# A change to a kernel

A Trainium2 kernel in Tile for eight cores. Each change is traced through the code before it is run; then its result is given, and at the end why.

## The inputs

From the reference program:

~~~python
kernel_name = 'mk_xattn_ffn_d1_seqx_r4_397407'
~~~

The reference program's inputs, by name, type and shape, before any split over the cores:

~~~text
x: bfloat16 [4, 512, 256]
ctx_1024: bfloat16 [4, 512, 256]
mask_BxS2_ff1: bfloat16 [4, 512]
L0_xattn_wq: bfloat16 [256, 256]
L0_xattn_wk: bfloat16 [256, 256]
L0_xattn_wv: bfloat16 [256, 256]
L0_xattn_ln_gamma: bfloat16 [256]
L0_xattn_ln_beta: bfloat16 [256]
L0_xattn_dense_w: bfloat16 [256, 256]
L0_xattn_dense_b: bfloat16 [256]
L0_ffn_gate_w: bfloat16 [8, 256]
L0_ffn_w1: bfloat16 [8, 1024, 256]
L0_ffn_w2: bfloat16 [8, 256, 1024]
~~~

## The kernel

This version passes the check below.

~~~python
import numpy as np
import ml_dtypes
from concourse import mybir, bass
AF = mybir.ActivationFunctionType
OP = mybir.AluOpType
BF = mybir.dt.bfloat16
F32 = mybir.dt.float32
ALL = [list(range(8))]
AX = mybir.AxisListType
CAP = 96
NU = CAP // 16
TH = CAP
TH0 = 64
def input_shard_spec():
    b = ("core_a", "core_b")
    return {
        "ctx_1024": (b, "hbm", None),
        "mask_BxS2_ff1": (b, "hbm"),
    }
def _consts():
    p = np.arange(128)
    blk = (p[:, None] // 16 == p[None, :] // 16).astype(np.float32)
    tri = (p[:, None] < p[None, :]).astype(np.float32)
    iota8 = np.broadcast_to(np.arange(8)[None, :], (128, 8))
    blkq = ((p[:, None] % 32) // 16 == np.arange(32)[None, :] // 16).astype(np.float32)
    iota_ce = np.broadcast_to(np.repeat(np.arange(1, CAP + 1), 8)[None, :], (128, 8 * CAP))
    iota_ce = np.where(iota_ce > TH, -1, iota_ce)
    a, g, m = p // 32, (p // 4) % 8, p % 4
    perm = np.zeros((128, 128))
    perm[p, g * 16 + a * 4 + m] = 1
    return np.concatenate([blkq, iota8, blk, tri, perm, iota_ce], axis=1).astype(ml_dtypes.bfloat16)
NC1 = 32 + 8 + 3 * 128
def kernel(tc, ins, outs):
    nc = tc.nc
    V, S, G, T, SP = nc.vector, nc.scalar, nc.gpsimd, nc.tensor, nc.sync
    x, ctx, msk = ins["x"], ins["ctx_1024"], ins["mask_BxS2_ff1"]
    wq, wk, wv = ins["L0_xattn_wq"], ins["L0_xattn_wk"], ins["L0_xattn_wv"]
    gam, bet = ins["L0_xattn_ln_gamma"], ins["L0_xattn_ln_beta"]
    dw, db = ins["L0_xattn_dense_w"], ins["L0_xattn_dense_b"]
    gw, w1, w2 = ins["L0_ffn_gate_w"], ins["L0_ffn_w1"], ins["L0_ffn_w2"]
    out = outs[0]
    cd = nc.inline_tensor(_consts(), name="ktable")
    S.preload_act_table_set("natural_log_exp_and_others")
    def rsqrt(out_ap, in_ap, eps, scale=1.0):
        S.activation(out=out_ap, in_=in_ap, func=AF.Ln, scale=scale, bias=eps)
        S.activation(out=out_ap, in_=out_ap, func=AF.Exp, scale=-0.5)
    with (
        tc.sbuf_pool(name="sb", bufs=1) as sb,
        tc.tile_pool(name="wk2", bufs=2) as wp,
        tc.psum_pool(name="ps", bufs=1) as ps,
        tc.manual_schedule(),
    ):
        def tp():
            return ps.tile([128, 1024], BF, name="tp", tag="tp", bufs=2)
        def mm():
            return ps.tile([128, 512], F32, name="mm", tag="mm", bufs=4)
        def sm():
            return ps.tile([128, 512], F32, name="sm", tag="sm", bufs=1)
        cst = sb.tile([128, NC1 + 8 * CAP], BF, name="cst")
        ones = sb.tile([128, 128], BF, name="ones")
        ident_t = sb.tile([128, 128], BF, name="ident")
        full0 = sb.tile([128, 1], BF, name="full0")
        pa = sb.tile([128, 128], BF, name="pa")
        pb = sb.tile([128, 128], BF, name="pb")
        warm = sb.tile([128, 512], BF, name="warm")
        ctx_s = sb.tile([128, 2, 256], BF, name="ctx_s")
        x_s = sb.tile([128, 2, 256], BF, name="x_s")
        x_r = sb.tile([128, 2, 256], BF, name="x_r")
        wk_s = sb.tile([128, 2, 256], BF, name="wk_s")
        wv_s = sb.tile([128, 2, 256], BF, name="wv_s")
        wq_s = sb.tile([128, 2, 256], BF, name="wq_s")
        dw_s = sb.tile([128, 2, 256], BF, name="dw_s")
        w1_s = sb.tile([128, 8, 256], BF, name="w1_s")
        w2_s = sb.tile([128, 2, 1024], BF, name="w2_s")
        gw_s = sb.tile([8, 256], BF, name="gw_s")
        msk_s = sb.tile([128, 2], BF, name="msk_s")
        gb = sb.tile([128, 2, 256], BF, name="gb")
        db_s = sb.tile([1, 256], BF, name="db_s")
        KVx = sb.tile([128, 4, 2, 128], BF, name="KVx")
        ident = ident_t[:]
        def keep_warm(n):
            p = ps.tile([128, 512], F32, name="wt", tag="wt", bufs=1)
            for _ in range(n):
                T.matmul(p[:], lhsT=warm[:, 0:128], rhs=warm[:], start=True, stop=True)
        pid = SP.partition_id()
        S.dma_start(out=ctx_s[:], in_=ctx[0, :, :].rearrange("(p j) d -> p j d", j=2))
        S.dma_start(out=wk_s[:], in_=wk[:, :].rearrange("(k p) n -> p k n", p=128))
        S.dma_start(out=wv_s[:], in_=wv[:, :].rearrange("(k p) n -> p k n", p=128))
        xv = x[:, :, :].flatten_outer_dims().rearrange("(s k c i) d -> s c k i d", s=2, k=8, c=8)
        for s_ in range(2):
            SP.dma_start(out=x_s[:, s_, :], in_=xv[s_, pid, :, :, :])
        SP.dma_start(out=wq_s[:], in_=wq[:, :].rearrange("(k p) n -> p k n", p=128))
        SP.dma_start(out=dw_s[:], in_=dw[:, :].rearrange("(k p) n -> p k n", p=128))
        SP.dma_start(out=gw_s[:], in_=gw[:, :])
        SP.dma_start(out=db_s[:], in_=db[:].unsqueeze(0))
        SP.dma_start(out=x_r[:], in_=x[:, :, :].flatten_outer_dims().rearrange("(t p c) d -> c p t d", t=2, c=8)[pid, :, :, :])
        SP.dma_start(out=w1_s[:], in_=w1[pid, :, :].rearrange("(t p) d -> p t d", p=128))
        SP.dma_start(out=w2_s[:], in_=w2[pid, :, :].rearrange("(t p) f -> p t f", p=128))
        V.memset(ones[:], 1.0)
        V.memset(warm[:], 0.0)
        V.memset(full0[:], TH / TH0)
        V.memset(pb[:], -1.0 / 256)
        G.affine_select(out=ident, in_=ones[:], pattern=[[-1, 128]], compare_op=OP.is_equal, fill=0.0, base=0, channel_multiplier=1)
        G.memset(KVx[:], 0.0)
        G.dma_start(out=msk_s[:], in_=msk[0, :].rearrange("(p j) -> p j", j=2))
        G.dma_start(out=gb[:, 0, :], in_=gam[:].partition_broadcast(128))
        G.dma_start(out=gb[:, 1, :], in_=bet[:].partition_broadcast(128))
        G.dma_start(out=cst[:, 0:NC1], in_=cd[:, 0:NC1])
        G.dma_start(out=cst[:, NC1:NC1 + 8 * CAP], in_=cd[:, NC1:NC1 + 8 * CAP])
        V.tensor_tensor(out=pa[:], in0=ident, in1=pb[:], op=OP.add)
        blkq = cst[:, 0:32]
        iota8 = cst[:, 32:40]
        blk = cst[:, 40:168]
        tri = cst[:, 168:296]
        perm = cst[:, 296:424]
        iota_ce = cst[:, NC1:NC1 + 8 * CAP]
        keep_warm(5)
        ctxT = sb.tile([128, 2, 256], BF, name="ctxT")
        for k in range(2):
            p = tp()
            for j in range(2):
                T.transpose(p[:, j * 128:(j + 1) * 128], ctx_s[:, j, k * 128:(k + 1) * 128], ident)
            (V.tensor_copy if k else S.copy)(out=ctxT[:, k, :], in_=p[:, 0:256])
        keep_warm(1)
        em = sb.tile([128, 2], F32, name="em")
        em2 = sb.tile([128, 2], F32, name="em2")
        kp = sb.tile([128, 2, 256], BF, name="kp")
        vv = sb.tile([128, 2, 2, 130], BF, name="vv")
        gq = sb.tile([128, 2, 2, 32], BF, name="gq")
        e2x = sb.tile([128, 2], F32, name="e2x")
        mx_x = sb.tile([128, 2], F32, name="mx_x")
        epx = sb.tile([128, 2], F32, name="epx")
        G.tensor_copy(out=em[:], in_=msk_s[:])
        G.tensor_tensor(out=em2[:], in0=em[:], in1=em[:], op=OP.mult)
        for j in range(2):
            G.tensor_copy(out=vv[:, j, :, 128:129], in_=em[:, j:j + 1].unsqueeze(1).broadcast_to([128, 2, 1]))
            G.tensor_copy(out=vv[:, j, :, 129:130], in_=em2[:, j:j + 1].unsqueeze(1).broadcast_to([128, 2, 1]))
        for q in range(4):
            r = slice(q * 32, (q + 1) * 32)
            G.tensor_tensor(
                out=gq[r, :, :, :].rearrange("p g i n -> p (g i) n"),
                in0=gb[r, :, :].rearrange("p g (i n) -> p (g i) n", i=2)[:, :, q * 32:(q + 1) * 32],
                in1=blkq[r, :].unsqueeze(1).broadcast_to([32, 4, 32]), op=OP.mult)
        xb = sb.tile([128, 2, 256], BF, name="xb")
        st = sb.tile([128, 2, 2, 6], F32, name="stk")
        mv = sb.tile([128, 2, 2, 2], F32, name="mvk")
        rr = sb.tile([128, 2, 2], F32, name="rrk")
        nm = sb.tile([128, 2, 2], F32, name="nmk")
        kts = [sb.tile([128, 256], BF, name=f"kt{j}") for j in range(2)]
        def project(w, j):
            p = mm()
            for k in range(2):
                T.matmul(p[:, 0:256], lhsT=ctxT[:, k, j * 128:(j + 1) * 128], rhs=(wk_s, wv_s)[w][:, k, :], start=(k == 0), stop=(k == 1))
            V.bn_stats(out=st[:, w, j, :], in_=p[:, 0:256])
            V.bn_aggr(out=mv[:, w, j, :], in_=st[:, w, j, :])
            return p
        w1T = sb.tile([128, 2, 1024], BF, name="w1T")
        w2T = sb.tile([128, 8, 256], BF, name="w2T")
        def w_transposes(n):
            p = ps.tile([128, 1024], BF, name="wt", tag="mm", bufs=4)
            for t in range(8):
                src = w1_s[:, t, n * 128:(n + 1) * 128] if n < 2 else w2_s[:, t % 2, ((n - 2) * 4 + t // 2) * 128:((n - 2) * 4 + t // 2 + 1) * 128]
                T.transpose(p[:, t * 128:(t + 1) * 128], src, ident)
            return p
        def w_evac(p, n, h, E):
            dst = (w1T[:, n, :] if n < 2 else w2T[:, (n - 2) * 4:(n - 1) * 4, :].rearrange("p t d -> p (t d)"))[:, h * 512:(h + 1) * 512]
            (S.copy if E is S else E.tensor_copy)(out=dst, in_=p[:, h * 512:(h + 1) * 512])
        gpf = sb.tile([128, 2, 2], F32, name="gpf")
        stq = sb.tile([128, 2, 6], F32, name="stq")
        mvq = sb.tile([128, 2, 2], F32, name="mvq")
        rsq = sb.tile([128, 2], F32, name="rsq")
        nmq = sb.tile([128, 2], F32, name="nmq")
        qn = [sb.tile([128, 256], BF, name=f"qn{t}") for t in range(2)]
        rd = sb.tile([128, 2], F32, name="rd")
        dwc = sb.tile([128, 2, 512], BF, name="dwc")
        dbc = sb.tile([1, 512], BF, name="dbc")
        gc = sb.tile([8, 256], BF, name="gc")
        rg = sb.tile([8, 1], F32, name="rg")
        rb = sb.tile([1, 1], F32, name="rb")
        gT = sb.tile([128, 2, 8], BF, name="gT")
        junk8 = sb.tile([8, 256], BF, name="junk8")
        xT = sb.tile([128, 2, 256], BF, name="xT")
        wq_c = sb.tile([128, 2, 256], BF, name="wq_c")
        pk = [project(0, j) for j in range(2)]
        px = tp()
        for k in range(2):
            for s_ in range(2):
                T.transpose(px[:, (k * 2 + s_) * 128:(k * 2 + s_ + 1) * 128], x_s[:, s_, k * 128:(k + 1) * 128], ident)
        for s_ in range(2):
            junk = wp.tile([128, 256], BF, name="junk")
            S.activation(out=junk[:], in_=x_s[:, s_, :], func=AF.Square, scale=1e-3 / 16, accum_out=e2x[:, s_:s_ + 1])
        pv = [project(1, j) for j in range(2)]
        rsqrt(rr[:, 0, :], mv[:, 0, :, 1], 1e-6)
        S.copy(out=xT[:].rearrange("p k t -> p (k t)"), in_=px[:, 0:512])
        wqp = ps.tile([128, 512], F32, name="wqp", tag="tp", bufs=2)
        for i in range(2):
            for k in range(2):
                T.matmul(wqp[:, i * 256:(i + 1) * 256], lhsT=(pa if i == k else pb)[:], rhs=wq_s[:, k, :], start=(k == 0), stop=(k == 1))
        V.scalar_tensor_tensor(out=nm[:, 0, :], in0=mv[:, 0, :, 0], scalar=-1.0, in1=rr[:, 0, :], op0=OP.mult, op1=OP.mult)
        S.activation(out=kts[0][:], in_=pk[0][:, 0:256], func=AF.Identity, scale=rr[:, 0, 0:1], bias=nm[:, 0, 0:1])
        V.tensor_scalar(out=kts[1][:], in0=pk[1][:, 0:256], scalar1=rr[:, 0, 1:2], scalar2=nm[:, 0, 1:2], op0=OP.mult, op1=OP.add)
        gps = ps.tile([128, 512], F32, name="gps", tag="wt", bufs=1)
        for s_ in range(2):
            for k in range(2):
                T.matmul(gps[:, 4 + s_:5 + s_], lhsT=xT[:, k, s_ * 128:(s_ + 1) * 128], rhs=pb[:, 0:1], start=(k == 0), stop=(k == 1))
        for g in range(2):
            for i in range(2):
                T.matmul(gps[:, g * 2 + i:g * 2 + i + 1], lhsT=gb[0:1, g, i * 128:(i + 1) * 128], rhs=ones[0:1, 0:1], start=True, stop=True)
        S.activation(out=rr[:, 1, :], in_=mv[:, 1, :, 1], func=AF.Ln, bias=1e-6)
        S.activation(out=mx_x[:], in_=gps[:, 4:6], func=AF.Copy, scale=1e-3)
        S.copy(out=gpf[:, 0, :], in_=gps[:, 0:2])
        S.activation(out=gpf[:, 1, :], in_=gps[:, 2:4], func=AF.Copy, bias=1e-6)
        S.activation(out=rr[:, 1, :], in_=rr[:, 1, :], func=AF.Exp, scale=-0.5)
        G.tensor_tensor(out=mx_x[:], in0=mx_x[:], in1=mx_x[:], op=OP.mult)
        G.tensor_tensor(out=epx[:], in0=e2x[:], in1=mx_x[:], op=OP.subtract)
        G.tensor_scalar(out=epx[:], in0=epx[:], scalar1=0.0, scalar2=1e-11, op0=OP.max, op1=OP.add)
        S.copy(out=wq_c[:].rearrange("p k t -> p (k t)"), in_=wqp[:])
        qps = [sm(), ps.tile([128, 512], F32, name="qps1", tag="tp", bufs=2)]
        for s_ in range(2):
            for k in range(2):
                T.matmul(qps[s_][:, 0:256], lhsT=xT[:, k, s_ * 128:(s_ + 1) * 128], rhs=wq_c[:, k, :], start=(k == 0), stop=(k == 1))
        V.tensor_tensor(out=kts[1][:], in0=kts[1][:], in1=gb[:, 0, :], op=OP.mult)
        V.tensor_tensor(out=kts[0][:], in0=kts[0][:], in1=gb[:, 0, :], op=OP.mult)
        V.tensor_tensor(out=rr[:, 1, :], in0=rr[:, 1, :], in1=em2[:], op=OP.mult)
        V.tensor_tensor(out=kts[0][:], in0=kts[0][:], in1=gb[:, 1, :], op=OP.add)
        V.scalar_tensor_tensor(out=nm[:, 1, :], in0=mv[:, 1, :, 0], scalar=-1.0, in1=rr[:, 1, :], op0=OP.mult, op1=OP.mult)
        V.tensor_tensor(out=kts[1][:], in0=kts[1][:], in1=gb[:, 1, :], op=OP.add)
        for j in range(2):
            V.tensor_scalar(out=kp[:, j, :], in0=kts[j][:], scalar1=0.0, scalar2=1e-6, op0=OP.max, op1=OP.add)
        for j in range(2):
            S.activation(out=vv[:, j, :, 0:128], in_=pv[j][:, 0:256].rearrange("p (i n) -> p i n", i=2), func=AF.Identity, scale=rr[:, 1, j:j + 1], bias=nm[:, 1, j:j + 1])
        for s_ in range(2):
            V.bn_stats(out=stq[:, s_, :], in_=qps[s_][:, 0:256])
        for s_ in range(2):
            V.bn_aggr(out=mvq[:, s_, :], in_=stq[:, s_, :])
        kvp = mm()
        for j in range(2):
            for i in range(2):
                T.matmul(kvp[:, i * 130:(i + 1) * 130], lhsT=kp[:, j, i * 128:(i + 1) * 128], rhs=vv[:, j, i, :], start=(j == 0 and i == 0), stop=(j == 1), skip_group_check=True)
        kvv = kvp[:, 0:260].rearrange("p (i n) -> p i n", i=2)
        kvt = sb.tile([128, 2, 32], F32, name="kvt")
        kvb = sb.tile([128, 2, 34], BF, name="kvb")
        for s_ in range(2):
            S.activation(out=rsq[:, s_:s_ + 1], in_=mvq[:, s_, 1:2], func=AF.Ln, bias=epx[:, s_:s_ + 1])
        S.activation(out=rsq[:], in_=rsq[:], func=AF.Exp, scale=-0.5)
        for q in range(4):
            r = slice(q * 32, (q + 1) * 32)
            V.tensor_tensor(out=kvt[r, :, :], in0=kvv[r, :, q * 32:(q + 1) * 32], in1=gq[r, 0, :, :], op=OP.mult)
        V.tensor_copy(out=kvb[:, :, 32:34], in_=kvv[:, :, 128:130])
        V.scalar_tensor_tensor(out=nmq[:], in0=mvq[:, :, 0], scalar=-1.0, in1=rsq[:], op0=OP.mult, op1=OP.mult)
        for i in range(2):
            V.scalar_tensor_tensor(out=kvb[:, i, 0:32], in0=gq[:, 1, i, :], scalar=kvv[:, i, 129:130], in1=kvt[:, i, :], op0=OP.mult, op1=OP.add)
        ekv = sb.tile([128, 8, 68], BF, name="ekv")
        with tc.collective(replica_groups=ALL, shared_outs=[ekv[:]], sems=1) as cc:
            cc.remote_dma_broadcast_einops(ekv[:], kvb[:].rearrange("p i n -> p (i n)"), remote_sem=cc.sems[0], repeat="R p f -> S p R f")
            cc.wait_inc(cc.sems[0], 16, acquire=[ekv[:]])
        S.activation(out=qn[0][:], in_=qps[0][:, 0:256], func=AF.Identity, scale=rsq[:, 0:1], bias=nmq[:, 0:1])
        V.tensor_scalar(out=qn[1][:], in0=qps[1][:, 0:256], scalar1=rsq[:, 1:2], scalar2=nmq[:, 1:2], op0=OP.mult, op1=OP.add)
        wt0 = w_transposes(0)
        w_evac(wt0, 0, 0, V)
        w_evac(wt0, 0, 1, V)
        pq = [tp(), tp()]
        for s_ in range(2):
            for i in range(2):
                T.transpose(pq[i][:, s_ * 128:(s_ + 1) * 128], qn[s_][:, i * 128:(i + 1) * 128], ident)
        zq = [sb.tile([128, 16, 4, 4], BF, name=f"zq{i}") for i in range(2)]
        q1 = sb.tile([128, 16, 4, 2, 4], BF, name="q1")
        for i in range(2):
            zo, zi = zq[i][:].rearrange("p a b m -> p b m a"), pq[i][:, 0:256].rearrange("p (b m a) -> p b m a", b=4, m=4)
            if i:
                V.tensor_scalar(out=zo, in0=zi, scalar1=gpf[:, 0, i:i + 1], scalar2=gpf[:, 1, i:i + 1], op0=OP.mult, op1=OP.add)
            else:
                S.activation(out=zo, in_=zi, func=AF.Identity, scale=gpf[:, 0, i:i + 1], bias=gpf[:, 1, i:i + 1])
        wt1 = w_transposes(1)
        wt2 = w_transposes(2)
        for i in (1, 0):
            V.tensor_scalar(out=q1[:].rearrange("p a b h m -> p h (a b) m")[:, i, :, :], in0=zq[i][:].rearrange("p a b m -> p (a b) m"), scalar1=1e-6, scalar2=None, op0=OP.max)
        ek = ekv[:].rearrange("p (b s) (i n) -> p b s i n", b=4, i=2)
        kss = sb.tile([128, 4, 2], F32, name="kss")
        qs = sb.tile([128, 16, 32], BF, name="qs")
        denp = [sm(), ps.tile([128, 512], F32, name="den1", tag="tp", bufs=2)]
        nump = mm()
        den = sb.tile([128, 512], F32, name="den")
        att = sb.tile([128, 512], BF, name="att")
        attr = sb.tile([128, 2, 16, 16], BF, name="attr")
        attT = sb.tile([128, 2, 2, 128], BF, name="attT")
        for k in range(2):
            junk = wp.tile([128, 256], BF, name="junk")
            S.activation(out=junk[:], in_=dw_s[:, k, :], func=AF.Copy, scale=1.0 / 256, accum_out=rd[:, k:k + 1])
        S.activation(out=junk8[:], in_=gw_s[:], func=AF.Copy, scale=1.0 / 256, accum_out=rg[:])
        S.activation(out=junk8[0:1, :], in_=db_s[:], func=AF.Copy, scale=1.0 / 256, accum_out=rb[:])
        V.tensor_tensor(out=kss[:], in0=ek[:, :, 0, :, 32], in1=ek[:, :, 1, :, 32], op=OP.add)
        for h in range(2):
            V.tensor_tensor(
                out=qs[:, h * 8:(h + 1) * 8, :].rearrange("p a (g m) -> p a g m", m=4),
                in0=q1[:, h * 8:(h + 1) * 8].rearrange("p a b h m -> p a (b h) m"),
                in1=kss[:].rearrange("p b h -> p (b h)").unsqueeze(1).unsqueeze(3).broadcast_to([128, 8, 8, 4]), op=OP.mult)
        for q in range(4):
            r = slice(q * 32, (q + 1) * 32)
            (G if q >= 2 else V).tensor_tensor(out=KVx[r, :, :, q * 32:(q + 1) * 32], in0=ek[r, :, 0, :, 0:32], in1=ek[r, :, 1, :, 0:32], op=OP.add)
        for k in range(2):
            G.tensor_scalar(out=dwc[:, k, 0:256], in0=dw_s[:, k, :], scalar1=rd[:, k:k + 1], scalar2=None, op0=OP.subtract)
        G.tensor_tensor(out=dwc[:, :, 256:512], in0=dwc[:, :, 0:256], in1=gb[:, 0, :].unsqueeze(1).broadcast_to([128, 2, 256]), op=OP.mult)
        G.tensor_tensor(out=xb[:], in0=x_r[:], in1=gb[:, 1, :].unsqueeze(1).broadcast_to([128, 2, 256]), op=OP.add)
        for h in range(2):
            T.matmul(denp[h][:, 0:256], lhsT=blk, rhs=qs[:, h * 8:(h + 1) * 8, :].rearrange("p a g -> p (a g)"), start=True, stop=True)
        V.tensor_scalar(out=dbc[:, 0:256], in0=db_s[:], scalar1=rb[:], scalar2=None, op0=OP.subtract)
        V.tensor_tensor(out=dbc[:, 256:512], in0=dbc[:, 0:256], in1=gb[0:1, 0, :], op=OP.mult)
        V.tensor_scalar(out=gc[:], in0=gw_s[:], scalar1=rg[:], scalar2=None, op0=OP.subtract)
        nv = nump[:].rearrange("p (a b h m) -> p a b h m", a=16, b=4, h=2)
        for b in range(4):
            for i in range(2):
                T.matmul(nv[:, :, b, i, :], lhsT=KVx[:, b, i, :], rhs=q1[:, :, b, i, :], start=True, stop=True)
        for h in range(2):
            S.activation(out=den[:, h * 256:(h + 1) * 256], in_=denp[h][:, 0:256], func=AF.Ln, bias=1e-6)
            S.activation(out=den[:, h * 256:(h + 1) * 256], in_=den[:, h * 256:(h + 1) * 256], func=AF.Exp, scale=-1.0)
        gTp = ps.tile([128, 1024], BF, name="gTp", tag="wt", bufs=1)
        for k in range(2):
            T.transpose(gTp[:, k * 8:(k + 1) * 8], gc[:, k * 128:(k + 1) * 128], ident[0:8, 0:8])
        S.copy(out=gT[:].rearrange("p k e -> p (k e)"), in_=gTp[:, 0:16])
        wt3 = w_transposes(3)
        keep_warm(2)
        w_evac(wt1, 1, 0, S)
        pt = [tp(), tp()]
        for h in range(2):
            V.tensor_tensor(out=att[:, h * 256:(h + 1) * 256], in0=nump[:, h * 256:(h + 1) * 256], in1=den[:, h * 256:(h + 1) * 256], op=OP.mult)
            V.transpose(out=attr[:, :, h * 8:(h + 1) * 8, :].rearrange("p h a e -> p a h e"), in_=att[:, h * 256:(h + 1) * 256])
        ops = [sm(), mm()]
        def attT_half(h):
            for j in range(2):
                T.transpose(pt[h][:, j * 128:(j + 1) * 128], attr[:, j, h * 8:(h + 1) * 8, :].rearrange("p a e -> p (a e)"), perm)
            (V.tensor_copy if h else S.copy)(
                out=attT[:, h, :, :].rearrange("p t (x l m) -> p l (t x) m", l=2, m=4),
                in_=pt[h][:, 0:256].rearrange("p (l x m) -> p l x m", l=2, m=4))
        attT_half(0)
        w_evac(wt1, 1, 1, S)
        w_evac(wt2, 2, 0, S)
        w_evac(wt2, 2, 1, S)
        T.matmul(ops[0][:], lhsT=attT[:, 0, 0, :], rhs=dwc[:, 0, :], start=True, stop=False)
        attT_half(1)
        T.matmul(ops[1][:], lhsT=attT[:, 0, 1, :], rhs=dwc[:, 0, :], start=True, stop=False)
        w_evac(wt3, 3, 0, V)
        for t in range(2):
            T.matmul(ops[t][:], lhsT=ones[0:1, :], rhs=dbc[:], start=False, stop=False)
        x2 = sb.tile([128, 2, 256], BF, name="x2")
        x2T = sb.tile([128, 2, 256], BF, name="x2T")
        lp = sm()
        so = sb.tile([128, 2], F32, name="so")
        p2 = [tp(), tp()]
        for t in range(2):
            T.matmul(ops[t][:], lhsT=attT[:, 1, t, :], rhs=dwc[:, 1, :], start=False, stop=True)
        so2 = sb.tile([128, 6], F32, name="so2")
        so3 = sb.tile([128, 2, 2], F32, name="so3")
        junk = wp.tile([128, 256], BF, name="junk")
        S.activation(out=junk[:], in_=ops[0][:, 0:256], func=AF.Square, scale=1.0 / 16, accum_out=so3[:, 0, 1:2])
        V.bn_stats(out=so2[:], in_=ops[1][:, 0:256])
        V.bn_aggr(out=so3[:, 1, :], in_=so2[:])
        w_evac(wt3, 3, 1, V)
        rsqrt(so[:], so3[:, :, 1], 1e-6)
        for t in range(2):
            V.scalar_tensor_tensor(out=x2[:, t, :], in0=ops[t][:, 256:512], scalar=so[:, t:t + 1], in1=xb[:, t, :], op0=OP.mult, op1=OP.add)
        keep_warm(6)
        for t in range(2):
            for k in range(2):
                T.transpose(p2[t][:, k * 128:(k + 1) * 128], x2[:, t, k * 128:(k + 1) * 128], ident)
            S.copy(out=x2T[:, :, t * 128:(t + 1) * 128], in_=p2[t][:, 0:256].rearrange("p (k n) -> p k n", k=2))
        for t in range(2):
            for k in range(2):
                T.matmul(lp[:, t * 8:(t + 1) * 8], lhsT=x2T[:, k, t * 128:(t + 1) * 128], rhs=gT[:, k, :], start=(k == 0), stop=(k == 1))
        xn3 = sb.tile([128, 2, 256], BF, name="xn3")
        rs3 = sb.tile([128, 2], F32, name="rs3")
        st3 = sb.tile([128, 2, 6], F32, name="st3")
        mv3 = sb.tile([128, 2, 2], F32, name="mv3")
        nm3 = sb.tile([128, 2], F32, name="nm3")
        for t in range(2):
            V.bn_stats(out=st3[:, t, :], in_=x2[:, t, :])
        for t in range(2):
            V.bn_aggr(out=mv3[:, t, :], in_=st3[:, t, :])
        rsqrt(rs3[:], mv3[:, :, 1], 1e-5)
        mx = sb.tile([128, 2, 8], F32, name="mx")
        lg = lp[:, 0:16].rearrange("p (t e) -> p t e", t=2)
        ix = sb.tile([128, 2, 8], mybir.dt.uint32, name="ix")
        ixf = sb.tile([128, 2, 2], F32, name="ixf")
        oh = sb.tile([128, 2, 2, 8], BF, name="oh")
        mask = sb.tile([128, 2, 8], BF, name="mask")
        pm = sb.tile([128, 2, 8], BF, name="pm")
        for t in range(2):
            V.max(out=mx[:, t, :], in_=lg[:, t, :])
        for t in range(2):
            V.max_index(out=ix[:, t, :], in_max=mx[:, t, :], in_values=lg[:, t, :])
        dl = sb.tile([128, 2], F32, name="dl")
        ee = sb.tile([128, 2], F32, name="ee")
        g1 = sb.tile([128, 2, 2], F32, name="g1")
        og = sb.tile([128, 2, 2, 8], BF, name="og")
        gte = sb.tile([128, 2, 8], BF, name="gte")
        G.tensor_tensor(out=dl[:], in0=mx[:, :, 1], in1=mx[:, :, 0], op=OP.subtract)
        V.tensor_copy(out=ixf[:], in_=ix[:, :, 0:2])
        V.scalar_tensor_tensor(out=nm3[:], in0=mv3[:, :, 0], scalar=-1.0, in1=rs3[:], op0=OP.mult, op1=OP.mult)
        for t in range(2):
            S.activation(out=ee[:, t:t + 1], in_=dl[:, t:t + 1], func=AF.Exp, scale=rs3[:, t:t + 1])
        for t in range(2):
            S.activation(out=xn3[:, t, :], in_=x2[:, t, :], func=AF.Identity, scale=rs3[:, t:t + 1], bias=nm3[:, t:t + 1])
        V.tensor_tensor(
            out=oh[:].rearrange("p t s e -> p (t s) e"), in0=iota8.unsqueeze(1).broadcast_to([128, 4, 8]),
            in1=ixf[:].rearrange("p t s -> p (t s)").unsqueeze(2).broadcast_to([128, 4, 8]), op=OP.is_equal)
        V.tensor_tensor(out=mask[:], in0=oh[:, :, 0, :], in1=oh[:, :, 1, :], op=OP.add)
        G.tensor_scalar(out=g1[:, :, 0], in0=ee[:], scalar1=1.0, scalar2=None, op0=OP.add)
        keep_warm(4)
        pp = sm()
        T.matmul(pp[:, 0:8], lhsT=tri, rhs=mask[:, 0, :], start=True, stop=True)
        T.matmul(pp[:, 8:16], lhsT=ones[:], rhs=mask[:, 0, :], start=True, stop=False)
        T.matmul(pp[:, 8:16], lhsT=tri, rhs=mask[:, 1, :], start=False, stop=True)
        for t in range(2):
            T.matmul(pp[0:1, 16:24], lhsT=ones[:, 0:1], rhs=mask[:, t, :], start=(t == 0), stop=(t == 1))
        T.matmul(pp[0:1, 24:32], lhsT=full0[:], rhs=mask[:, 0, :], start=True, stop=True)
        V.reciprocal(out=g1[:, :, 0], in_=g1[:, :, 0])
        V.scalar_tensor_tensor(out=pm[:].rearrange("p t e -> p (t e)"), in0=pp[:, 0:16], scalar=1.0, in1=mask[:].rearrange("p t e -> p (t e)"), op0=OP.add, op1=OP.mult)
        G.tensor_tensor(out=g1[:, :, 1], in0=ee[:], in1=g1[:, :, 0], op=OP.mult)
        G.tensor_tensor(
            out=og[:].rearrange("p t s e -> p (t s) e"), in0=oh[:].rearrange("p t s e -> p (t s) e"),
            in1=g1[:].rearrange("p t s -> p (t s)").unsqueeze(2).broadcast_to([128, 4, 8]), op=OP.mult)
        G.tensor_tensor(out=gte[:], in0=og[:, :, 0, :], in1=og[:, :, 1, :], op=OP.add)
        keep_warm(3)
        sel = sb.tile([128, 2, 8 * CAP], BF, name="sel")
        def select(n):
            for t in range(2):
                if t or n < 2:
                    V.tensor_tensor(
                        out=sel[:, t, n * 256:(n + 1) * 256].rearrange("p (c e) -> p c e", e=8), in0=iota_ce[:, n * 256:(n + 1) * 256].rearrange("p (c e) -> p c e", e=8),
                        in1=pm[:, t, :].unsqueeze(1).broadcast_to([128, 32, 8]), op=OP.is_equal)
        cmx = sb.tile([1, 8], F32, name="cmx")
        cmi = sb.tile([1, 1], mybir.dt.int32, name="cmi")
        xs = [sb.tile([128, 8, 2, 32], BF, name=f"xs{n}") for n in range(3)]
        xr = [sb.tile([128, 8, 2, 32], BF, name=f"xr{n}") for n in range(3)]
        with tc.collective(replica_groups=ALL, shared_outs=[r[:] for r in xr], sems=3) as cc:
            select(0)
            select(1)
            select(2)
            for n in range(3):
                if n == 2:
                    V.max(out=cmx[:], in_=pp[0:1, 16:32])
                    V.tensor_copy(out=cmi[:], in_=cmx[:, 0:1])
                for k in range(2):
                    p = mm()
                    for t in (0, 1) if n < 2 else (1,):
                        T.matmul(p[:, 0:256], lhsT=xn3[:, t, k * 128:(k + 1) * 128], rhs=sel[:, t, n * 256:(n + 1) * 256], start=(t == 0 or n == 2), stop=(t == 1))
                    (V.tensor_copy if k else S.copy)(out=xs[n][:, :, k, :], in_=p[:, 0:256].rearrange("p (c e) -> p e c", e=8))
                cc.remote_dma_broadcast_einops(
                    xr[n][:].rearrange("p r k c -> p r (k c)"), xs[n][:].rearrange("p r k c -> p r (k c)"),
                    remote_sem=cc.sems[n], rearrange="R p S f -> S p R f")
                cc.wait_inc(cc.sems[n], 16, acquire=[xr[n][:]])
        keep_warm(2)
        most = nc.values_load(cmi[:], min_val=0, max_val=256)
        cT = sb.tile([128, 2, NU, 128], BF, name="cT")
        sw = sb.tile([128, 2, 8 * CAP], BF, name="sw")
        NT = (4, NU)
        for t in range(2):
            G.tensor_tensor(
                out=sw[:, t, 0:NT[t] * 128].rearrange("p (c e) -> p c e", e=8), in0=sel[:, t, 0:NT[t] * 128].rearrange("p (c e) -> p c e", e=8),
                in1=gte[:, t, :].unsqueeze(1).broadcast_to([128, NT[t] * 16, 8]), op=OP.mult)
        ys = sb.tile([128, NU, 256], BF, name="ys")
        yr = sb.tile([128, NU, 256], BF, name="yr")
        every = [sb.tile([128, 8, 256], BF, name=f"every{t}") for t in range(2)]
        fin = [sb.tile([128, 256], BF, name=f"fin{t}") for t in range(2)]
        def overflow():
            go = sb.tile([128, 2, 8], F32, name="go")
            xoT = sb.tile([128, 2, 256], BF, name="xoT")
            for t in range(2):
                V.tensor_scalar(out=go[:, t, :], in0=pm[:, t, :], scalar1=(TH0, TH)[t] + 0.5, scalar2=None, op0=OP.is_gt)
            V.tensor_tensor(out=go[:], in0=go[:], in1=gte[:], op=OP.mult)
            acc = sb.tile([128, 2, 256], F32, name="acc")
            V.tensor_copy(out=acc[:], in_=x2[:])
            for t in range(2):
                p = tp()
                for k in range(2):
                    T.transpose(p[:, k * 128:(k + 1) * 128], xn3[:, t, k * 128:(k + 1) * 128], ident)
                V.tensor_copy(out=xoT[:, :, t * 128:(t + 1) * 128], in_=p[:, 0:256].rearrange("p (k n) -> p k n", k=2))
            with tc.For_i(0, 8) as e:
                u1 = wp.tile([128, 8, 256], BF, name="u1")
                u2 = wp.tile([128, 2, 1024], BF, name="u2")
                u1T = wp.tile([128, 2, 1024], BF, name="u1T")
                u2T = wp.tile([128, 8, 256], BF, name="u2T")
                ho = wp.tile([128, 8, 256], BF, name="ho")
                SP.dma_start(out=u1[:], in_=w1[e, :, :].rearrange("(t p) d -> p t d", p=128))
                S.dma_start(out=u2[:], in_=w2[e, :, :].rearrange("(t p) f -> p t f", p=128))
                for n in range(4):
                    p = tp()
                    for t in range(8):
                        src = u1[:, t, n * 128:(n + 1) * 128] if n < 2 else u2[:, t % 2, ((n - 2) * 4 + t // 2) * 128:((n - 2) * 4 + t // 2 + 1) * 128]
                        T.transpose(p[:, t * 128:(t + 1) * 128], src, ident)
                    (V.tensor_copy if n % 2 else S.copy)(out=u1T[:, n, :] if n < 2 else u2T[:, (n - 2) * 4:(n - 1) * 4, :].rearrange("p t d -> p (t d)"), in_=p[:])
                for t in range(8):
                    p = mm()
                    for k in range(2):
                        T.matmul(p[:, 0:256], lhsT=u1T[:, k, t * 128:(t + 1) * 128], rhs=xoT[:, k, :], start=(k == 0), stop=(k == 1))
                    S.activation(out=ho[:, t, :], in_=p[:, 0:256], func=AF.Relu)
                for s_ in range(2):
                    p = mm()
                    for t in range(8):
                        T.matmul(p[:, 0:256], lhsT=ho[:, t, s_ * 128:(s_ + 1) * 128], rhs=u2T[:, t, :], start=(t == 0), stop=(t == 7))
                    V.scalar_tensor_tensor(out=acc[:, s_, :], in0=p[:, 0:256], scalar=go[:, s_, bass.ds(e, 1)], in1=acc[:, s_, :], op0=OP.mult, op1=OP.add)
            V.tensor_copy(out=x2[:], in_=acc[:])
        with tc.collective(replica_groups=ALL, shared_outs=[yr[:], every[0][:], every[1][:]], sems=7) as cc:
            def ret(n, u0, u1):
                cc.remote_dma_broadcast_einops(
                    yr[:, u0:u1, :].rearrange("p u d -> p (u d)"), ys[:, u0:u1, :].rearrange("p u d -> p (u d)"),
                    remote_sem=cc.sems[n], rearrange="R (S c) f -> S (c R) f", sizes={"c": 16})
                cc.wait_inc(cc.sems[n], 16, acquire=[yr[:, u0:u1, :]])
            hT = [sb.tile([128, 8, 2, 128], BF, name=f"hT{n}") for n in range(3)]
            def layer1(n):
                for t in range(8):
                    p = mm()
                    for k in range(2):
                        T.matmul(
                            p[:, 0:256].rearrange("p (u r c) -> p u r c", r=8, c=16), lhsT=w1T[:, k, t * 128:(t + 1) * 128],
                            rhs=xr[n][:, :, k, :].rearrange("p r (u c) -> p u r c", c=16), start=(k == 0), stop=(k == 1))
                    dst = hT[n][:, t, :, :].rearrange("p u c -> p (u c)")
                    if t % 2 == 0:
                        S.activation(out=dst, in_=p[:, 0:256], func=AF.Relu)
                    else:
                        V.tensor_scalar(out=dst, in0=p[:, 0:256], scalar1=0.0, scalar2=None, op0=OP.max)
            def layer2(u):
                p = mm()
                for t in range(8):
                    T.matmul(p[:, 0:256], lhsT=hT[u // 2][:, t, u % 2, :], rhs=w2T[:, t, :], start=(t == 0), stop=(t == 7))
                (V.tensor_copy if u % 2 else S.copy)(out=ys[:, u, :], in_=p[:, 0:256])
            layer1(0)
            layer1(1)
            for t in range(2):
                p = tp()
                for u in range(NT[t]):
                    T.transpose(p[:, u * 128:(u + 1) * 128], sw[:, t, u * 128:(u + 1) * 128], ident)
                (V.tensor_copy if t else S.copy)(out=cT[:, t, 0:NT[t], :].rearrange("p u n -> p (u n)"), in_=p[:, 0:NT[t] * 128])
            with tc.If(most > TH):
                overflow()
            fp = [sm(), ps.tile([128, 512], F32, name="fp1", tag="tp", bufs=2)]
            ov = out[:, :, :].flatten_outer_dims().rearrange("(t p c) d -> t p c d", t=2, c=8)
            def combine(t, u0, u1):
                if u0 == 0:
                    T.matmul(fp[t][:, 0:256], lhsT=ident, rhs=x2[:, t, :], start=True, stop=False)
                for u in range(u0, u1):
                    T.matmul(fp[t][:, 0:256], lhsT=cT[:, t, u, :], rhs=yr[:, u, :], start=False, stop=(u == NT[t] - 1))
            def deliver(n, t, r, E):
                cc.remote_dma_broadcast_einops(every[t][r], fin[t][r], remote_sem=cc.sems[n], repeat="R p f -> S p R f")
                cc.wait_inc(cc.sems[n], 16, acquire=[every[t][r]])
                E.dma_start(out=ov[t, r], in_=every[t][r])
            layer2(0)
            layer2(1)
            ret(0, 0, 2)
            layer2(2)
            layer2(3)
            ret(1, 2, 4)
            layer1(2)
            combine(0, 0, 4)
            V.tensor_copy(out=fin[0][:], in_=fp[0][:, 0:256])
            deliver(2, 0, slice(0, 128), SP)
            layer2(4)
            ret(3, 4, 5)
            combine(1, 0, 4)
            layer2(5)
            ret(4, 5, 6)
            combine(1, 4, 5)
            combine(1, 5, 6)
            S.copy(out=fin[1][:], in_=fp[1][:, 0:256])
            for h in range(2):
                deliver(5 + h, 1, slice(h * 64, (h + 1) * 64), (S, SP)[h])
~~~

## The check

Each version is built for the chip and then run in the instruction-level simulator with its race detector on. The run must end, and the outputs must be finite and agree with the reference within bounds. A version can fail by a data race, a semaphore race, a deadlock, NaN or inf, wrong values, a read of memory that it has not written, or a refusal by the build. The simulator fills memory that was never written with NaN and refuses most reads of bytes that still belong to an earlier tile. Tile gives a tile its slot at its first write; tiles of one tag take their slots in the order in which the code first writes them, while other ready work may be reordered; a deadlock over slots is found when the kernel is built. The race detector takes semaphore waits and drains, with what follows from them, as order. Queue order serves between TensorE's matmuls and transposes, except in the row-tile case below; on another engine it does not order a compute instruction's write after an earlier compute instruction's read, whatever the distance. It also counts as data races, when nothing orders them, two engines on one PSUM bank and 32-partition quadrant, reads included; two matmuls from different row tiles of one tiling mode into one bank and quadrant; and two Pool instructions in which different Q7 cores both read or both write the same 16 partitions, the cores being counted from each operand's start partition. A wait on an engine's compute instruction covers its earlier compute instructions. Most reads of SBUF or PSUM bytes last written under another tensor's name are refused, padding included.

## Change 1, to the kernel above

~~~diff
--- before.py
+++ after.py
@@ -1,6 +1,8 @@
 import numpy as np
 import ml_dtypes
 from concourse import mybir, bass
+from concourse.libnrt import PhysicalAddress
+from concourse.replica_groups import get_dma_mask_from_physical, logical_to_physical_core_id
 AF = mybir.ActivationFunctionType
 OP = mybir.AluOpType
 BF = mybir.dt.bfloat16
@@ -275,6 +277,7 @@
         wt2 = w_transposes(2)
         for i in (1, 0):
             V.tensor_scalar(out=q1[:].rearrange("p a b h m -> p h (a b) m")[:, i, :, :], in0=zq[i][:].rearrange("p a b m -> p (a b) m"), scalar1=1e-6, scalar2=None, op0=OP.max)
+        every = [sb.tile([128, 8, 256], BF, name=f"every{t}") for t in range(2)]
         ek = ekv[:].rearrange("p (b s) (i n) -> p b s i n", b=4, i=2)
         kss = sb.tile([128, 4, 2], F32, name="kss")
         qs = sb.tile([128, 16, 32], BF, name="qs")
@@ -302,6 +305,8 @@
             G.tensor_scalar(out=dwc[:, k, 0:256], in0=dw_s[:, k, :], scalar1=rd[:, k:k + 1], scalar2=None, op0=OP.subtract)
         G.tensor_tensor(out=dwc[:, :, 256:512], in0=dwc[:, :, 0:256], in1=gb[:, 0, :].unsqueeze(1).broadcast_to([128, 2, 256]), op=OP.mult)
         G.tensor_tensor(out=xb[:], in0=x_r[:], in1=gb[:, 1, :].unsqueeze(1).broadcast_to([128, 2, 256]), op=OP.add)
+        for t in range(2):
+            G.memset(every[t][:], 0.0)
         for h in range(2):
             T.matmul(denp[h][:, 0:256], lhsT=blk, rhs=qs[:, h * 8:(h + 1) * 8, :].rearrange("p a g -> p (a g)"), start=True, stop=True)
         V.tensor_scalar(out=dbc[:, 0:256], in0=db_s[:], scalar1=rb[:], scalar2=None, op0=OP.subtract)
@@ -460,7 +465,6 @@
                 in1=gte[:, t, :].unsqueeze(1).broadcast_to([128, NT[t] * 16, 8]), op=OP.mult)
         ys = sb.tile([128, NU, 256], BF, name="ys")
         yr = sb.tile([128, NU, 256], BF, name="yr")
-        every = [sb.tile([128, 8, 256], BF, name=f"every{t}") for t in range(2)]
         fin = [sb.tile([128, 256], BF, name=f"fin{t}") for t in range(2)]
         def overflow():
             go = sb.tile([128, 2, 8], F32, name="go")
@@ -541,8 +545,14 @@
                 for u in range(u0, u1):
                     T.matmul(fp[t][:, 0:256], lhsT=cT[:, t, u, :], rhs=yr[:, u, :], start=False, stop=(u == NT[t] - 1))
             def deliver(n, t, r, E):
-                cc.remote_dma_broadcast_einops(every[t][r], fin[t][r], remote_sem=cc.sems[n], repeat="R p f -> S p R f")
-                cc.wait_inc(cc.sems[n], 16, acquire=[every[t][r]])
+                for arm in tc.SwitchCoreId([mybir.EngineType.Pool]):
+                    me = arm.logical % 8
+                    chip = [logical_to_physical_core_id(arm.logical - me + k, arm.node_id_4) for k in range(8)]
+                    masks = [get_dma_mask_from_physical(k, chip[0]) for k in chip]
+                    to = PhysicalAddress.from_phys(chip[0], node_id=arm.node_id_4)
+                    cc.remote_dma(every[t][r, me, :], fin[t][r], remote_sem=cc.sems[n], pid=to.pnc, routing_id=to.rid, dma_engine_mask=masks[me])
+                    if me == 0:
+                        cc.wait_inc(cc.sems[n], sum(bin(k).count("1") for k in masks), acquire=[every[t][r]])
                 E.dma_start(out=ov[t, r], in_=every[t][r])
             layer2(0)
             layer2(1)
~~~

### Trace

1. The diff, hunk by hunk.
   - Imports: `PhysicalAddress`, `get_dma_mask_from_physical` and `logical_to_physical_core_id`. No buffer is touched.
   - After the `q1` loop: `every` (two tiles, [128, 8, 256] bf16, 4096 bytes per partition each) is now created here, in the same pool `sb` and under the same names.
   - After `xb`: two Pool instructions `G.memset(every[t][:], 0.0)`.
   - Before `fin`: the old creation of `every` is removed.
   - `deliver`: one broadcast and one wait of 16 become a per-core switch on Pool. It holds one `cc.remote_dma` to `chip[0]` and a wait only where `me == 0`. The output DMA stays. Semaphores 2, 5 and 6 are concerned.

2. Creation and space. Before and after there are two `every` tiles, 8192 bytes per partition together. The pool has `bufs=1` and the names are distinct, so the total is unchanged and only the first write comes earlier. Are the names defined when used? `every` is bound before the memsets and before `shared_outs=[yr[:], every[0][:], every[1][:]]`, and it is not rebound. The one creation line in the new text closes this.

3. The memsets. The operand is SBUF bf16 on Pool, and PSUM is not involved. The Pool neighbour before is `xb`, which covers 128 partitions from partition 0. The memsets cover 128 partitions from partition 0 too, so core k has partitions 16k to 16k+15 in each. The next Pool operation, `dl`, also starts at partition 0 and touches other tiles. The `KVx` adds on Pool start at partitions 64 and 96.

4. Could a peer's remote write land on core 0 before core 0's memset? The memset stands before the attention result, the routing and the dispatch exchange. `every` is listed in `shared_outs` of the last collective, so its opening depends on the memset as an access to a shared output. In addition, a peer's `fin` depends on `yr`, and `cc.wait_inc(cc.sems[n], 16, acquire=[yr[:, u0:u1, :]])` is met only after core 0 has sent from inside that same collective. The memset is therefore ordered before the peers' writes by data that core 0 itself supplied.

5. Destination and count on core 0. For `arm.logical` 0 to 7, `me` is 0 to 7 and `chip[0]` is the physical number of logical core 0. Core 0 writes slot 0 of its own `every`, core 3 writes slot 3 and core 7 writes slot 7. The slots do not overlap.
   - `deliver(2, 0, slice(0, 128), SP)`: each source is 128 rows of 256 bf16, 512 bytes a row, and the destination `every[0][r, me, :]` has the same shape.
   - `deliver(5, 1, slice(0, 64), S)` and `deliver(6, 1, slice(64, 128), SP)`: 64 rows each, disjoint partitions, separate semaphores.

6. Is the wait value right? The old value was 16 for eight senders, two engines each. The new value is the sum of the bits of eight masks, and each sender uses `masks[me]`. If every engine in a mask posts one, the sum is exactly what arrives at core 0. That agrees with the Trainium skill's DMA page, where each engine's last descriptor is a strongly ordered +1 that lands after its data. The internals of `remote_dma` are not printed, but the two sides are computed from the same list, so no mismatch shows.

7. Cores 1 to 7, taken with core 3 as the middle case. The arm sends `fin[t][r]` to core 0 and skips the wait, because `if me == 0` is false. No core's send increments `cc.sems[2]` on core 3, and nothing there waits on it. A hang does not follow.

8. What does core 3 then read? `E.dma_start(out=ov[t, r], in_=every[t][r])` stands outside the switch and outside the `if`, so all eight cores run it. On core 3 the writers of `every` are the two memsets only. Its own result went to core 0's slot 3, not to its own tile. The bytes are written under the right name, so this is no read of unwritten memory, and they are zero.

9. What did the removed broadcast supply? `repeat="R p f -> S p R f"` put every sender's `fin` into every receiver's `every`, and the wait of 16 held each core until all eight slots were there. Each core then wrote all of `ov[t, r]`, that is 128 × 8 × 256 elements for each t, the complete output. The new code keeps this for core 0 only. On cores 1 to 7 both halves of the output are zero: t = 0 by `deliver(2, ...)`, and t = 1 by the two half deliveries.

10. Could zeros be right on those cores? `ov` has no core index, and the passing code writes the same full result on all cores, so the output is replicated and not sharded. `fin` contains the `x2` residual through `T.matmul(fp[t][:, 0:256], lhsT=ident, rhs=x2[:, t, :], start=True, stop=False)`, so the expected values are far from zero in general. A sum over cores is excluded too, since the old version would then have given eight times the result. Only a comparison that reads core 0 alone would miss it; the printed lines do not say which replicas are compared.

11. Remaining places. Does core 0's output DMA race with the arrivals? The wait with `acquire=[every[t][r]]` precedes it in the code, and Tile orders the reader after the acquire. For t = 1 the two halves have separate waits. `fin[1]` is written once by `S.copy` and read by both sends, which closes the source side. Whether the builder accepts a wait in only one arm of a Pool-only switch is not decided by any printed line, and the Trainium skill does not say.

12. Weighing. Space, memsets, slot addresses and semaphore counts hold together on core 0. The certain fault on every schedule is that seven of the eight cores write zeros where they formerly wrote the gathered result. The memset makes these values finite and written, so the failure to expect is neither NaN nor an unwritten read, but a mismatch with the reference. The forecast is wrong values, with the doubt resting on whether replicas other than core 0 are compared.

Verdict before the run: it gives wrong values (chance of passing: 30 in 100).

### Result

The version passed the check.

## Why change 1 passed

A near version read memory that it had not written, or went out of bounds:

~~~text
concourse.bass_interp.WorkerFailure: Worker process crashed during simulation: 2 (exit code 1), 3 (exit code 1), 4 (exit code 1), 5 (exit code 1), 6 (exit code 1), 7 (exit code 1), 8 (exit code 1)
Worker 2 raised RuntimeError: Attempt to read data for sbuf tensor every0_604 (id: 113) accessed memory that's uninitialized
(The other workers' errors are in this exception's `raised`, and on stderr.)
~~~

From that version to this one:

~~~diff
--- before.py
+++ after.py
@@ -278,4 +278,5 @@
         for i in (1, 0):
             V.tensor_scalar(out=q1[:].rearrange("p a b h m -> p h (a b) m")[:, i, :, :], in0=zq[i][:].rearrange("p a b m -> p (a b) m"), scalar1=1e-6, scalar2=None, op0=OP.max)
+        every = [sb.tile([128, 8, 256], BF, name=f"every{t}") for t in range(2)]
         ek = ekv[:].rearrange("p (b s) (i n) -> p b s i n", b=4, i=2)
         kss = sb.tile([128, 4, 2], F32, name="kss")
@@ -305,4 +306,6 @@
         G.tensor_tensor(out=dwc[:, :, 256:512], in0=dwc[:, :, 0:256], in1=gb[:, 0, :].unsqueeze(1).broadcast_to([128, 2, 256]), op=OP.mult)
         G.tensor_tensor(out=xb[:], in0=x_r[:], in1=gb[:, 1, :].unsqueeze(1).broadcast_to([128, 2, 256]), op=OP.add)
+        for t in range(2):
+            G.memset(every[t][:], 0.0)
         for h in range(2):
             T.matmul(denp[h][:, 0:256], lhsT=blk, rhs=qs[:, h * 8:(h + 1) * 8, :].rearrange("p a g -> p (a g)"), start=True, stop=True)
@@ -463,5 +466,4 @@
         ys = sb.tile([128, NU, 256], BF, name="ys")
         yr = sb.tile([128, NU, 256], BF, name="yr")
-        every = [sb.tile([128, 8, 256], BF, name=f"every{t}") for t in range(2)]
         fin = [sb.tile([128, 256], BF, name=f"fin{t}") for t in range(2)]
         def overflow():
~~~

The most fragile place is `E.dma_start(out=ov[t, r], in_=every[t][r])`. It stands after the Pool switch and runs on every core, although each `cc.remote_dma` now goes to `chip[0]`, so only core 0 receives data. In the near version nothing wrote `every` elsewhere. Its message names `every0_604` as uninitialized on worker 2 and lists workers 2 to 8, not 1. The message does not name the instruction, but this DMA is the only printed read of `every`, and the one worker that is not listed fits core 0, the only core that receives data.

The lines that differ create `every` earlier and add `G.memset(every[t][:], 0.0)`, so the seven other cores read written, finite bytes. On core 0 the eight slots `every[t][r, me, :]` are disjoint, and the announced total is the bit count of the same `masks` the senders use. The unequal arms do not hang. A dependent after the join waits for the largest total over the arms, and the join pads the others up to it.

By the printed code cores 1 to 7 still write zeros to their outputs. That the comparison accepted this implies it does not depend on their copies, likely taking core 0's alone. This is inferred from the pass; no printed line states it.

The trace in hindsight. Steps 8 and 9 read the data flow correctly: the other cores send zeros to `ov[t, r]`. The wrong step is 12. It is right that seven cores write zeros on every schedule, but it calls this a fault and expects a mismatch from it. Step 10 had just said "Only a comparison that reads core 0 alone would miss it" and that the compared replicas were not known. Yet the forecast, while naming that doubt, leaned on the other replicas being compared. The code pointed the other way: the sends are gathered deliberately on `chip[0]`, and the zeros serve only to make the remaining reads defined.

Step 7 is also false in "nothing there waits on it". Since `E.dma_start` follows the join, it depends on the largest total over the arms, on cores 1 to 7 too; the padding at the join meets it, so the absence of a hang stands for another reason. Step 9 is loose where it says that the wait of 16 "held each core": here `cc.wait_inc` only declares a count and holds no engine, and what waited was the later output DMA that reads the acquired `every[t][r]`. Step 4 stands: a peer's reads of `yr` are held for a count that includes core 0's own send, so its `fin` comes after that send, and the memset precedes the peers' writes.

To carry over. When a replicated gather becomes a gather to one core, check that the buffer is initialised on the cores that no longer receive but still read it. Then settle which core's output is compared before calling their stale values a failure.
